# A change to a kernel

A Trainium2 kernel in Tile for eight cores. Each change is traced through the code before it is run; then its result is given, and at the end why.

## The inputs

From the reference program:

~~~python
kernel_name = 'mk_seq_preln_d1_jaxref_r8_e69fda'
_drawn_inputs = setup_float32
def setup_float32(seed: int=0):
    np.random.seed(seed)
    _w = jnp.asarray
    def _L0_attn_setup():
        import jax, jax.numpy as jnp
        import numpy as np
        B, S, D_IN, D_OUT = (4, 256, 256, 256)
        key = jax.random.key(0)
        k1, k2, k3, k4 = jax.random.split(key, 4)
        x = jax.random.normal(k1, (B, S, D_IN), dtype=jnp.float32)
        scale = 1.0 / np.sqrt(D_IN)
        Wq = jax.random.normal(k2, (D_IN, D_OUT), dtype=jnp.float32) * scale
        Wk = jax.random.normal(k3, (D_IN, D_OUT), dtype=jnp.float32) * scale
        Wv = jax.random.normal(k4, (D_IN, D_OUT), dtype=jnp.float32) * scale
        return {'x': x, 'Wq': Wq, 'Wk': Wk, 'Wv': Wv}
    _L0_attn_in = _L0_attn_setup()
    def _L0_ffn_setup():
        import jax, jax.numpy as jnp
        import numpy as np
        B, S, H = (4, 128, 256)
        E = 16
        K = 2
        I = 128
        N_SHARED = 2
        I_SHARED = I * N_SHARED
        RATIO = 0.1
        EPS = 1e-09
        def _swiglu(x, wg, wu, wd):
            return jax.nn.silu(x @ wg) * (x @ wu) @ wd
        key = jax.random.key(0)
        ks = jax.random.split(key, 9)
        scale = 0.02
        x = jax.random.normal(ks[0], (B, S, H), dtype=jnp.float32)
        centroids = jax.random.normal(ks[1], (E, H), dtype=jnp.float32)
        gate_bias = jnp.zeros((E,), dtype=jnp.float32)
        wg_s = jax.random.normal(ks[2], (H, I_SHARED), dtype=jnp.float32) * scale
        wu_s = jax.random.normal(ks[3], (H, I_SHARED), dtype=jnp.float32) * scale
        wd_s = jax.random.normal(ks[4], (I_SHARED, H), dtype=jnp.float32) * scale
        wg = jax.random.normal(ks[5], (E, H, I), dtype=jnp.float32) * scale
        wu = jax.random.normal(ks[6], (E, H, I), dtype=jnp.float32) * scale
        wd = jax.random.normal(ks[7], (E, I, H), dtype=jnp.float32) * scale
        return {'x': x, 'centroids': centroids, 'gate_bias': gate_bias, 'wg_s': wg_s, 'wu_s': wu_s, 'wd_s': wd_s, 'wg': wg, 'wu': wu, 'wd': wd}
    _L0_ffn_in = _L0_ffn_setup()
    _d = {'L0_attn_x': _L0_attn_in['x'], 'L0_attn_Wq': _L0_attn_in['Wq'], 'L0_attn_Wk': _L0_attn_in['Wk'], 'L0_attn_Wv': _L0_attn_in['Wv'], 'L0_ffn_centroids': _L0_ffn_in['centroids'], 'L0_ffn_gate_bias': _L0_ffn_in['gate_bias'], 'L0_ffn_wg_s': _L0_ffn_in['wg_s'], 'L0_ffn_wu_s': _L0_ffn_in['wu_s'], 'L0_ffn_wd_s': _L0_ffn_in['wd_s'], 'L0_ffn_wg': _L0_ffn_in['wg'], 'L0_ffn_wu': _L0_ffn_in['wu'], 'L0_ffn_wd': _L0_ffn_in['wd']}
    _x0 = _d['L0_attn_x']
    _d['L0_attn_x'] = jax.random.normal(jax.random.fold_in(jax.random.key(0), 1), (4, 512, 256), dtype=_x0.dtype)
    del _x0
    return _d
def setup_float32(seed=0):
    import zlib
    import numpy as np
    out = dict(_drawn_inputs(seed))
    spreads = {'L0_ffn_gate_bias': (0.0, 0.8)}
    factors = {'L0_ffn_centroids': 8.0,
     'L0_ffn_wg_s': 8.0,
     'L0_ffn_wu_s': 8.0,
     'L0_ffn_wd_s': 8.0,
     'L0_ffn_wg': 6.837,
     'L0_ffn_wu': 6.769,
     'L0_ffn_wd': 6.769}
    for name, (base, spread) in spreads.items():
        noise = np.random.default_rng([zlib.crc32(name.encode()), seed]).standard_normal(out[name].shape)
        drawn = base * np.exp(spread * noise) if base else spread * noise
        out[name] = jnp.asarray(drawn.astype(out[name].dtype))
    for name, factor in factors.items():
        out[name] = (out[name] * factor).astype(out[name].dtype)
    return out
def setup_inputs():
    return {k: jnp.asarray(v).astype(jnp.bfloat16) for k, v in setup_float32(0).items()}
~~~

## The kernel

This version passes the check below.

~~~python
import numpy as np
import ml_dtypes
from concourse import bass, mybir
from concourse.libnrt import (
    PhysicalAddress,
    get_dma_mask_from_physical,
    logical_to_physical_core_id,
)
from concourse.masks import make_identity
F32 = mybir.dt.float32
F16 = mybir.dt.float16
BF = mybir.dt.bfloat16
AF = mybir.ActivationFunctionType
ALU = mybir.AluOpType
AX = mybir.AxisListType
E_N = 16
EPS_LN = 1e-5
EPS_W = 1e-9
NODE = 128
ORDER = """
bn0:D w2:P twq:P ag0:D bn1:D ag1:D ra0:A rb0:A xn0:D ra1:A cwq:A bn3:D twk:P w5:P xt0:P
rb1:A bn2:D ag3:D cwk:A w2:P m0:P ag2:D rap:A rbp:A xn1:D cp0:D xt1:P cp1:A xn3:D xn2:D
m1:P mc1:A xt3:P xt2:P mc0:D w1:P q0:P sm0:P cp2:D cp3:A q1:P sm1:P qc0:A sc0:P mx0:D
qc1:A sc1:P ex0:A v0:P mx1:D ri0:D ct:P vc0:A cc:D pt0:P pc0:D v1:P av0:P x20:D ex1:A
ri1:D bs0:D ba0:D cs:P cd:A vc1:A w3:P pt1:P pc1:A w11:P av1:P la0:A lb0:A xa0:D xb0:D
st0:P lc0:A xh0:D ht0:P x21:D hc0:D w6:P g00:P xa1:D xb1:G lg0:P tl:A bs1:D ba1:D tm0:D
g03:P ve1:D pw1:G zz0:D az0:D sl0:A si00:A ge0:D gb0:G u00:P rr0:D sp0:G bi0:G st1:P
g01:P lc1:A g04:P si03:A lg1:P xh1:D ht1:P hu00:D dn00:P tp0:D tz0:D mr0:D tm1:D u01:P
af0:G se0:D we0:D hc1:A g13:P si01:A zz1:G az1:D sl1:A wr0:D mw0:G si04:A ge1:D mt0:P
mc_0:A md0a:S rr1:D g02:P si13:A u02:P si02:A hu01:D g14:P u14:P gb1:G sp1:G af1:G bi1:D
tp1:D si14:A tz1:D mr1:D se1:D we1:D wr1:D mw1:G hu02:D hm01:G mt1:P g10:P mc_1:A md1b:U
hu14:D u04:P hu04:D u13:P hu13:D si10:A g11:P z0:V si11:A md1a:Q u11:P hu11:D hm11:G
g12:P u03:P si12:A u12:P hm02:D dn02:P dn01:P hu03:D md0b:T hm04:D dn04:P hm03:D dn03:P
hu12:D hm12:D u10:P yy0:D dn12:P dn11:P hm14:D dn14:P hm13:D hu10:D fin0:G dn10:P dn13:P
yy1:D fin1:G
"""
def input_shard_spec():
    return {"L0_attn_x": (("core_a", "core_b"), None, None)}
def _mask_table():
    t = np.zeros((2, 128, 768), np.float32)
    q = np.arange(128)[:, None]
    for h in range(2):
        t[h, :, :256] = np.where(np.arange(256)[None, :] <= h * 128 + q, 0.0, -1e30)
        t[h, :, 256:] = np.where(
            np.arange(512)[None, :] <= (3 - h) * 128 + q, 0.0, -1e30
        )
    return t.astype(ml_dtypes.bfloat16)
def kernel(tc, ins, outs):
    nc = tc.nc
    pid = nc.partition_id()
    half = pid % 2
    V, S, G, T, SP = nc.vector, nc.scalar, nc.gpsimd, nc.tensor, nc.sync
    x_d = ins["L0_attn_x"]
    out_d = outs[0]
    groups = [list(range(8))]
    mask_dram = nc.inline_tensor(_mask_table(), name="causal_table")
    ET = mybir.EngineType
    with (
        tc.sbuf_pool(name="const", bufs=1) as cp,
        tc.sbuf_pool(name="work", bufs=1) as wp,
        tc.sbuf_pool(name="ring", bufs=3) as rp,
        tc.tile_pool(name="dram", bufs=1, space=bass.MemoryType.DRAM) as dp,
        tc.psum_pool(name="mm", bufs=4) as pmm,
        tc.psum_pool(name="tp", bufs=2) as ptp,
        tc.psum_pool(name="acc", bufs=2) as pacc,
    ):
        S.preload_act_table_set("natural_log_exp_and_others")
        x_sb = cp.tile([128, 4, 256], BF, name="x_sb")
        xr = x_d[0].rearrange("(t p) d -> p t d", p=128)
        wq_sb = cp.tile([128, 2, 256], BF, name="wq_sb")
        wk_sb = cp.tile([128, 2, 256], BF, name="wk_sb")
        wv_sb = cp.tile([128, 2, 256], BF, name="wv_sb")
        def rows2(w):
            return w.rearrange("(p c) d -> p c d", c=2)
        SP.dma_start(out=x_sb[:, 0:2], in_=xr[:, 0:2])
        S.dma_start(out=wq_sb[:], in_=rows2(ins["L0_attn_Wq"][:, :]))
        SP.dma_start(out=wk_sb[:], in_=rows2(ins["L0_attn_Wk"][:, :]))
        S.dma_start(out=x_sb[:, 2:4], in_=xr[:, 2:4])
        SP.dma_start(out=wv_sb[:], in_=rows2(ins["L0_attn_Wv"][:, :]))
        cmask = cp.tile([128, 768], BF, name="cmask")
        SP.dma_start(
            out=cmask[:], in_=mask_dram[bass.ds(half, 1)].rearrange("o p k -> p (o k)")
        )
        cen_sb = cp.tile([16, 256], BF, name="cen_sb")
        SP.dma_start(out=cen_sb[:], in_=ins["L0_ffn_centroids"][:, :])
        gb_sb = cp.tile([128, 16], BF, name="gb_sb")
        SP.dma_start(
            out=gb_sb[:], in_=ins["L0_ffn_gate_bias"][None, :].broadcast_to([128, 16])
        )
        wgs_sb = cp.tile([128, 2, 256], BF, name="wgs_sb")
        wus_sb = cp.tile([128, 2, 256], BF, name="wus_sb")
        wds_sb = cp.tile([128, 2, 256], BF, name="wds_sb")
        SP.dma_start(out=wgs_sb[:], in_=rows2(ins["L0_ffn_wg_s"][:, :]))
        SP.dma_start(out=wus_sb[:], in_=rows2(ins["L0_ffn_wu_s"][:, :]))
        wg_sb, wu_sb, wd_sb = [], [], []
        for g in range(4):
            wg_t = cp.tile([128, 4, 2, 128], BF, name=f"wg{g}")
            wu_t = cp.tile([128, 4, 2, 128], BF, name=f"wu{g}")
            es = slice(4 * g, 4 * g + 4)
            for t, k in ((wg_t, "L0_ffn_wg"), (wu_t, "L0_ffn_wu")):
                SP.dma_start(
                    out=t[:], in_=ins[k][es].rearrange("e (p c) i -> p e c i", c=2)
                )
            wg_sb.append(wg_t)
            wu_sb.append(wu_t)
            if g == 0:
                SP.dma_start(
                    out=wds_sb[:],
                    in_=ins["L0_ffn_wd_s"].rearrange("(k p) d -> p k d", p=128),
                )
            if g % 2 == 1:
                wd_t = cp.tile([128, 8, 256], BF, name=f"wd{g}")
                ed = slice(4 * g - 4, 4 * g + 4)
                SP.dma_start(
                    out=wd_t[:], in_=ins["L0_ffn_wd"][ed].rearrange("e i d -> i e d")
                )
                wd_sb.append(wd_t)
        idb = cp.tile([128, 128], BF, name="idb")
        idh = cp.tile([128, 128], F16, name="idh")
        eps_t = cp.tile([128, 1], F32, name="eps_t")
        nhalf = cp.tile([128, 1], F32, name="nhalf")
        junk = cp.tile([128, 128], BF, name="junk")
        recv = cp.tile([128, 2, 8, 256], BF, name="recv")
        w = pacc.tile([128, 128], F32, name="w_ps", tag="acc")
        def warm(n):
            for _ in range(n):
                T.matmul(w[:], junk[:], junk[:], start=True, stop=True)
        O = {}
        t_ = {}
        def put(n, f):
            O[n] = f
        def psum(pool, shape, dt, name):
            tag = {id(pmm): "mm", id(ptp): "tp", id(pacc): "acc"}[id(pool)]
            return pool.tile(shape, dt, name=name, tag=tag)
        def copy_on(e, o, i):
            if e == "A":
                S.copy(out=o, in_=i)
            else:
                V.tensor_copy(out=o, in_=i)
        def VG(e):
            return G if e == "G" else V
        def wt(name, shape, dt=F32):
            return wp.tile([128] + shape, dt, name=name)
        wT = {n: wt(n + "T", [2, 2, 128], BF) for n in ("wq", "wk")}
        m_sb = [wt(f"m_sb{c}", [2, 128], F16) for c in range(2)]
        def def_w(n, w):
            def tr(e):
                t = t_["t" + n] = psum(ptp, [128, 2, 2, 128], BF, "tw")
                for dc in range(2):
                    for ci in range(2):
                        T.transpose(
                            t[:, dc, ci, :], w[:, ci, dc * 128 : dc * 128 + 128], idb[:]
                        )
            put("t" + n, tr)
            put("c" + n, lambda e: copy_on(e, wT[n][:], t_["t" + n][:]))
        def_w("wq", wq_sb)
        def_w("wk", wk_sb)
        def def_m(ci):
            def mm(e):
                t = t_[f"m{ci}"] = psum(pmm, [128, 256], F32, "m_ps")
                for dc in range(2):
                    T.matmul(
                        t[:],
                        wT["wq"][:, dc, ci, :],
                        wT["wk"][:, dc, :, :],
                        start=dc == 0,
                        stop=dc == 1,
                    )
            put(f"m{ci}", mm)
            put(f"mc{ci}", lambda e: copy_on(e, m_sb[ci][:], t_[f"m{ci}"][:]))
        def_m(0)
        def_m(1)
        st = [wt(f"st{t}", [6]) for t in range(4)]
        mv = [wt(f"mv{p}", [2, 2]) for p in range(2)]
        rs = [wt(f"rs{p}", [2]) for p in range(2)]
        xn = [wt(f"xn{t}", [256], F16) for t in range(4)]
        xnT = wt("xnT", [2, 512], F16)
        v_sb = [wt(f"v_sb{p}", [2, 256], F16) for p in range(2)]
        def def_ln(t):
            p, i = t // 2, t % 2
            put(f"bn{t}", lambda e: V.bn_stats(out=st[t][:], in_=x_sb[:, t, :]))
            put(f"ag{t}", lambda e: V.bn_aggr(out=mv[p][:, i, :], in_=st[t][:]))
            put(
                f"xn{t}",
                lambda e: V.tensor_scalar(
                    out=xn[t][:],
                    in0=x_sb[:, t, :],
                    scalar1=mv[p][:, i, 0:1],
                    scalar2=rs[p][:, i : i + 1],
                    op0=ALU.subtract,
                    op1=ALU.mult,
                ),
            )
            def tr(e):
                x = t_[f"xt{t}"] = psum(ptp, [128, 2, 128], F16, "xt_ps")
                for c in range(2):
                    T.transpose(x[:, c, :], xn[t][:, c::2], idh[:])
            put(f"xt{t}", tr)
            put(
                f"cp{t}",
                lambda e: copy_on(
                    e, xnT[:, :, t * 128 : t * 128 + 128], t_[f"xt{t}"][:]
                ),
            )
        for t in range(4):
            def_ln(t)
        def def_pair(p):
            for key, sl_ in (("0", 0), ("1", 1)) if p == 0 else (("p", None),):
                cs_ = slice(0, 2) if sl_ is None else slice(sl_, sl_ + 1)
                def rab(key, cs_):
                    put(
                        "ra" + key,
                        lambda e: S.activation(
                            out=rs[p][:, cs_], in_=mv[p][:, cs_, 1], func=AF.Ln,
                            bias=eps_t[:],
                        ),
                    )
                    put(
                        "rb" + key,
                        lambda e: S.activation(
                            out=rs[p][:, cs_], in_=rs[p][:, cs_], func=AF.Exp, scale=-0.5
                        ),
                    )
                rab(key, cs_)
            def v(e):
                x = t_[f"v{p}"] = psum(pmm, [128, 2, 256], F32, "v_ps")
                for i in range(2):
                    t = 2 * p + i
                    for c in range(2):
                        T.matmul(
                            x[:, i, :],
                            xnT[:, c, t * 128 : t * 128 + 128],
                            wv_sb[:, c, :],
                            start=c == 0,
                            stop=c == 1,
                        )
            put(f"v{p}", v)
            put(f"vc{p}", lambda e: copy_on(e, v_sb[p][:], t_[f"v{p}"][:]))
        def_pair(0)
        def_pair(1)
        cT = wt("cT", [2, 16], BF)
        ones = wt("ones", [128], BF)
        csum = wt("csum", [16])
        def cen_t(e):
            x = t_["ct"] = psum(ptp, [128, 2, 16], BF, "cT_ps")
            for c in range(2):
                T.transpose(x[:, c, :], cen_sb[:, c::2], idb[0:16, 0:16])
        def cen_s(e):
            x = t_["cs"] = psum(ptp, [128, 16], F32, "cs_ps")
            for c in range(2):
                T.matmul(x[:], ones[:], cT[:, c, :], start=c == 0, stop=c == 1)
        put("ct", cen_t)
        put("cc", lambda e: copy_on(e, cT[:], t_["ct"][:]))
        put("cs", cen_s)
        put("cd", lambda e: S.mul(out=csum[:], in_=t_["cs"][:], mul=-1.0))
        put("tl", lambda e: S.preload_act_table_set("silu_and_others"))
        acc = [None] * 2
        left = [[], []]
        ys = [None] * 2
        mD_, mall_ = [None] * 2, [None] * 2
        def def_tile(j):
            nk = 256 if j == 0 else 512
            nb = nk // 128
            mo = 0 if j == 0 else 256
            tix = half if j == 0 else 3 - half
            qT = wt(f"qT{j}", [2, 128], F16)
            p_sb = wt(f"p_sb{j}", [nk], F16)
            pT = wt(f"pT{j}", [nb, 128], F16)
            nmx, sm, ri = wt(f"nmx{j}", [1]), wt(f"sm{j}", [1]), wt(f"ri{j}", [1])
            x2 = wt(f"x2_{j}", [256])
            def q(e):
                x = t_[f"q{j}"] = psum(pmm, [128, 2, 128], F32, "q_ps")
                for cj in range(2):
                    for ci in range(2):
                        T.matmul(
                            x[:, cj, :],
                            m_sb[ci][:, cj, :],
                            xnT[:, ci, bass.ds(tix * 128, 128)],
                            start=ci == 0,
                            stop=ci == 1,
                        )
            def qc(e):
                if e == "A":
                    S.mul(out=qT[:], in_=t_[f"q{j}"][:], mul=1.0 / 16.0)
                else:
                    V.tensor_scalar_mul(
                        out=qT[:], in0=t_[f"q{j}"][:], scalar1=1.0 / 16.0
                    )
            def smk(e):
                x = t_[f"s{j}"] = psum(pmm, [128, 512], F32, "s_ps")
                T.matmul(
                    x[:, 0:nk], idb[:], cmask[:, mo : mo + nk], start=True, stop=False
                )
            def sc(e):
                for c in range(2):
                    T.matmul(
                        t_[f"s{j}"][:, 0:nk],
                        qT[:, c, :],
                        xnT[:, c, 0:nk],
                        start=False,
                        stop=c == 1,
                    )
            put(f"q{j}", q)
            put(f"qc{j}", qc)
            put(f"sm{j}", smk)
            put(f"sc{j}", sc)
            put(
                f"mx{j}",
                lambda e: V.reduce_max(
                    out=nmx[:], in_=t_[f"s{j}"][:, 0:nk], axis=AX.X, negate=True
                ),
            )
            put(
                f"ex{j}",
                lambda e: S.activation(
                    out=p_sb[:],
                    in_=t_[f"s{j}"][:, 0:nk],
                    func=AF.Exp,
                    bias=nmx[:],
                    accum_out=sm[:],
                ),
            )
            def pt(e):
                x = t_[f"pt{j}"] = psum(ptp, [128, 4, 128], F16, "pt_ps")
                for b in range(nb):
                    T.transpose(x[:, b, :], p_sb[:, b * 128 : b * 128 + 128], idh[:])
            put(f"pt{j}", pt)
            put(f"pc{j}", lambda e: copy_on(e, pT[:], t_[f"pt{j}"][:, 0:nb, :]))
            put(f"ri{j}", lambda e: V.reciprocal(out=ri[:], in_=sm[:]))
            def av(e):
                x = t_[f"av{j}"] = psum(pmm, [128, 256], F32, "a_ps")
                for b in range(nb):
                    T.matmul(
                        x[:],
                        pT[:, b, :],
                        v_sb[b // 2][:, b % 2, :],
                        start=b == 0,
                        stop=b == nb - 1,
                    )
            put(f"av{j}", av)
            put(
                f"x2{j}",
                lambda e: V.scalar_tensor_tensor(
                    out=x2[:],
                    in0=t_[f"av{j}"][:],
                    scalar=ri[:],
                    in1=x_sb[:, bass.ds(tix, 1), :].rearrange("p o d -> p (o d)"),
                    op0=ALU.mult,
                    op1=ALU.add,
                ),
            )
            st2, mv2, rs2 = wt(f"st2_{j}", [6]), wt(f"mv2_{j}", [2]), wt(f"rs2_{j}", [1])
            ve = wt(f"ve{j}", [1])
            xh = wt(f"xh{j}", [256], F16)
            hT = wt(f"hT{j}", [2, 128], F16)
            put(f"bs{j}", lambda e: V.bn_stats(out=st2[:], in_=x2[:]))
            put(f"ba{j}", lambda e: V.bn_aggr(out=mv2[:], in_=st2[:]))
            put(
                f"la{j}",
                lambda e: S.activation(
                    out=rs2[:], in_=mv2[:, 1:2], func=AF.Ln, bias=eps_t[:]
                ),
            )
            put(
                f"lb{j}",
                lambda e: S.activation(out=rs2[:], in_=rs2[:], func=AF.Exp, scale=-0.5),
            )
            put(
                f"ve{j}",
                lambda e: V.tensor_scalar_add(
                    out=ve[:], in0=mv2[:, 1:2], scalar1=EPS_LN
                ),
            )
            put(
                f"pw{j}",
                lambda e: G.tensor_tensor(
                    out=rs2[:], in0=ve[:], in1=nhalf[:], op=ALU.pow
                ),
            )
            put(
                f"xh{j}",
                lambda e: V.tensor_scalar(
                    out=xh[:],
                    in0=x2[:],
                    scalar1=mv2[:, 0:1],
                    scalar2=rs2[:],
                    op0=ALU.subtract,
                    op1=ALU.mult,
                ),
            )
            def ht(e):
                x = t_[f"ht{j}"] = psum(ptp, [128, 2, 128], F16, "t2_ps")
                for c in range(2):
                    T.transpose(x[:, c, :], xh[:, c::2], idh[:])
            put(f"ht{j}", ht)
            put(f"hc{j}", lambda e: copy_on(e, hT[:], t_[f"ht{j}"][:]))
            xs = wt(f"xs{j}", [2, 256], BF)
            lT = wt(f"lT{j}", [4, 128], BF)
            put(f"xa{j}", lambda e: copy_on(e, xs[:, 0, :], x2[:]))
            put(
                f"xb{j}",
                lambda e: (G if e == "G" else V).tensor_sub(
                    out=xs[:, 1, :], in0=x2[:], in1=xs[:, 0, :]
                ),
            )
            def stt(e):
                x = t_[f"st{j}"] = psum(ptp, [128, 4, 128], BF, "t3_ps")
                for k in range(4):
                    T.transpose(x[:, k, :], xs[:, k // 2, k % 2 :: 2], idb[:])
            put(f"st{j}", stt)
            put(f"lc{j}", lambda e: copy_on(e, lT[:], t_[f"st{j}"][:]))
            def lg(e):
                x = t_[f"lg{j}"] = psum(ptp, [128, 16], F32, "l_ps")
                for k in range(4):
                    T.matmul(
                        x[:], lT[:, k, :], cT[:, k % 2, :], start=k == 0, stop=k == 3
                    )
            put(f"lg{j}", lg)
            ws = wt(f"ws{j}", [1])
            tm, zz, az, ge, geb, rr, sl, sp, bi, rp_ = (
                wt(f"{n}{j}", [16])
                for n in ("tm", "zz", "az", "ge", "geb", "rr", "sl", "sp", "bi", "rep")
            )
            aff, sel, wse = (wt(f"{n}{j}", [17]) for n in ("aff", "sel", "wse"))
            top = wt(f"top{j}", [8])
            m16 = wt(f"m16_{j}", [128], F16)
            def init(e):
                G.memset(aff[:, 16:17], EPS_W)
                G.memset(sel[:, 16:17], 1.0)
                G.memset(m16[:], 0.0)
            put(f"init{j}", init)
            put(
                f"tm{j}",
                lambda e: V.scalar_tensor_tensor(
                    out=tm[:], in0=csum[:], scalar=mv2[:, 0:1], in1=t_[f"lg{j}"][:],
                    op0=ALU.mult, op1=ALU.add,
                ),
            )
            put(
                f"zz{j}",
                lambda e: VG(e).tensor_scalar(
                    out=zz[:], in0=tm[:], scalar1=rs2[:], scalar2=1e-30,
                    op0=ALU.mult, op1=ALU.add,
                ),
            )
            put(
                f"az{j}",
                lambda e: V.scalar_tensor_tensor(
                    out=az[:], in0=zz[:], scalar=-1.0, in1=zz[:],
                    op0=ALU.mult, op1=ALU.max,
                ),
            )
            put(
                f"sl{j}",
                lambda e: S.activation(out=sl[:], in_=az[:], func=AF.Silu, scale=-1.0),
            )
            put(
                f"ge{j}",
                lambda e: VG(e).tensor_single_scalar(
                    out=ge[:], in_=zz[:], scalar=0.0, op=ALU.is_ge
                ),
            )
            put(f"gb{j}", lambda e: VG(e).tensor_add(out=geb[:], in0=ge[:], in1=gb_sb[:]))
            put(f"rr{j}", lambda e: V.reciprocal(out=rr[:], in_=zz[:]))
            put(f"sp{j}", lambda e: VG(e).tensor_mul(out=sp[:], in0=sl[:], in1=rr[:]))
            put(f"bi{j}", lambda e: VG(e).tensor_add(out=bi[:], in0=sp[:], in1=geb[:]))
            put(
                f"af{j}",
                lambda e: VG(e).tensor_add(out=aff[:, 0:16], in0=sp[:], in1=ge[:]),
            )
            put(f"tp{j}", lambda e: V.max(out=top[:], in_=bi[:]))
            put(f"tz{j}", lambda e: V.memset(top[:, 2:8], -3.0e38))
            put(
                f"mr{j}",
                lambda e: V.match_replace(
                    out=rp_[:], in_to_replace=top[:], in_values=bi[:], imm_value=-3.0e38
                ),
            )
            put(
                f"se{j}",
                lambda e: V.tensor_tensor(
                    out=sel[:, 0:16], in0=rp_[:], in1=bi[:], op=ALU.not_equal
                ),
            )
            put(
                f"we{j}",
                lambda e: V.scalar_tensor_tensor(
                    out=wse[:], in0=sel[:], scalar=1.0, in1=aff[:],
                    op0=ALU.mult, op1=ALU.mult, accum_out=ws[:],
                ),
            )
            put(f"wr{j}", lambda e: V.reciprocal(out=ws[:], in_=ws[:]))
            put(
                f"mw{j}",
                lambda e: VG(e).tensor_scalar_mul(
                    out=m16[:, 0:16], in0=wse[:, 0:16], scalar1=ws[:]
                ),
            )
            dma = f"md{j}a:" in ORDER
            if dma:
                mT = cp.tile([16, 128], BF, name=f"mT{j}")
                mD = dp.tile([16, 128], BF, name=f"mD{j}")
                mall = [wt(f"mall{j}{q}", [8, 128], BF) for q in range(2)]
                def mtr(e):
                    x = t_[f"mt{j}"] = psum(ptp, [128, 128], F16, "mt_ps")
                    T.transpose(x[:], m16[:], idh[:])
                mD_[j], mall_[j] = mD, mall
                def mread(jj, q):
                    SP.dma_start(
                        out=mall_[jj][q][:],
                        in_=mD_[jj][8 * q : 8 * q + 8, :][None].broadcast_to(
                            [128, 8, 128]
                        ),
                    )
                def mdma(e):
                    SP.dma_start(out=mD[:], in_=mT[:])
                    mread(0, j)
                    if j:
                        mread(1, 0)
                        mread(1, 1)
                put(f"mt{j}", mtr)
                put(f"mc_{j}", lambda e: copy_on(e, mT[:], t_[f"mt{j}"][0:16, :]))
                put(f"md{j}a", mdma)
                put(f"md{j}b", lambda e: None)
            def def_group(g):
                nu = 2 if g == 0 else 4
                k = f"{j}{g}"
                sg = wt(f"sg{k}", [nu, 128], BF)
                hu = wt(f"hu{k}", [nu, 128], BF)
                h = hu if g == 0 else wt(f"h{k}", [nu, 128], BF)
                left[j].append(g)
                def gate(key, wsh, we):
                    def f(e):
                        x = t_[key + k] = psum(pmm, [128, nu, 128], F32, key + "_ps")
                        for i in range(nu):
                            for c in range(2):
                                lw = (
                                    wsh[:, c, i * 128 : i * 128 + 128]
                                    if g == 0
                                    else we[g - 1][:, i, c, :]
                                )
                                T.matmul(
                                    x[:, i, :], lw, hT[:, c, :], start=c == 0, stop=c == 1
                                )
                    return f
                put("g" + k, gate("g", wgs_sb, wg_sb))
                put("u" + k, gate("u", wus_sb, wu_sb))
                put(
                    "si" + k,
                    lambda e: S.activation(out=sg[:], in_=t_["g" + k][:], func=AF.Silu),
                )
                def hum(e):
                    if g == 0:
                        V.scalar_tensor_tensor(
                            out=hu[:], in0=sg[:], scalar=0.1, in1=t_["u" + k][:],
                            op0=ALU.mult, op1=ALU.mult,
                        )
                    else:
                        V.tensor_mul(out=hu[:], in0=sg[:], in1=t_["u" + k][:])
                put("hu" + k, hum)
                if g:
                    ms = None if dma else wt(f"ms{k}", [4, 128], BF)
                    def mb(e):
                        x = t_["mb" + k] = psum(ptp, [128, 4, 128], F32, "mb_ps")
                        for i in range(4):
                            ee = 4 * (g - 1) + i
                            T.matmul(
                                x[:, i, :],
                                m16[:, ee : ee + 1].broadcast_to([128, 128]),
                                idh[:],
                                start=True,
                                stop=True,
                            )
                    put("mb" + k, mb)
                    put("ms" + k, lambda e: S.copy(out=ms[:], in_=t_["mb" + k][:]))
                    put(
                        "hm" + k,
                        lambda e: (G if e == "G" else V).tensor_mul(
                            out=h[:], in0=hu[:],
                            in1=mall[(g - 1) // 2][:, (4 * g - 4) % 8 : (4 * g - 4) % 8 + 4, :] if dma else ms[:],
                        ),
                    )
                    put(
                        "hd" + k,
                        lambda e: V.tensor_mul(
                            out=h[:], in0=hu[:], in1=t_["mb" + k][:]
                        ),
                    )
                def down(e):
                    first = len(left[j]) == 5
                    left[j].remove(g)
                    if first:
                        acc[j] = psum(pacc, [128, 256], F32, "o_ps")
                    for i in range(nu):
                        ee = 4 * (g - 1) + i
                        wdw = wds_sb[:, i, :] if g == 0 else wd_sb[ee // 8][:, ee % 8, :]
                        T.matmul(
                            acc[j][:],
                            h[:, i, :],
                            wdw,
                            start=first and i == 0,
                            stop=not left[j] and i == nu - 1,
                        )
                put("dn" + k, down)
            for g in range(5):
                def_group(g)
            def yy(e):
                ys[j] = wt(f"y{j}", [256], BF)
                V.tensor_add(out=ys[j][:], in0=acc[j][:], in1=x2[:])
            put(f"yy{j}", yy)
        def_tile(0)
        def_tile(1)
        def finish(j, cc):
            ov = out_d.rearrange("b (t p) d -> p b t d", p=128)
            for arm in tc.SwitchCoreId([ET.Pool, ET.SP]):
                par = arm.node_id_4 & 1
                lg = arm.logical % NODE
                lg0 = lg - lg % 8
                src = logical_to_physical_core_id(lg, par, trn_type="TRN2")
                dst = logical_to_physical_core_id(lg0, par, trn_type="TRN2")
                r = lg % 8
                pa = PhysicalAddress.from_phys(dst)
                if r:
                    cc.remote_dma(
                        recv[:, j, r if j == 0 else r ^ 1, :],
                        ys[j][:],
                        remote_sem=cc.sems[j],
                        pid=pa.pnc,
                        routing_id=arm.pa.rid,
                        dma_engine_mask=get_dma_mask_from_physical(src, dst),
                    )
                if r == 0:
                    if j == 0:
                        cc.wait_entry_barrier(synchronizes=[])
                    G.tensor_copy(out=recv[:, j, j, :], in_=ys[j][:])
                    tot = 0
                    for k in range(1, 8):
                        sk = logical_to_physical_core_id(lg0 + k, par, trn_type="TRN2")
                        tot += bin(get_dma_mask_from_physical(sk, dst)).count("1")
                    cc.wait_inc(cc.sems[j], tot, acquire=[recv[:, j]])
                    for t in range(2):
                        SP.dma_start(out=ov[:, :, 2 * j + t, :], in_=recv[:, j, t::2, :])
        with (
            tc.collective(replica_groups=groups, shared_outs=[recv[:]], sems=2) as cc,
            tc.manual_schedule(engines={ET.PE, ET.Activation, ET.DVE, ET.Pool, ET.SP}),
        ):
            V.memset(junk[:], 0.0)
            V.memset(eps_t[:], EPS_LN)
            make_identity(nc, idb[:])
            G.tensor_copy(out=idh[:], in_=idb[:])
            G.memset(nhalf[:], -0.5)
            G.memset(ones[:], 1.0)
            O["init0"]("G")
            O["init1"]("G")
            warm(20)
            for word in ORDER.split():
                n, e = word.split(":")
                if n in O:
                    O[n](e)
                elif n.startswith("fin"):
                    finish(int(n[3]), cc)
                else:
                    warm(int(n[1:]))
~~~

## The check

Each version is built for the chip and then run in the instruction-level simulator with its race detector on. The run must end, and the outputs must be finite and agree with the reference within bounds. A version can fail by a data race, a semaphore race, a deadlock, NaN or inf, wrong values, a read of memory that it has not written, or a refusal by the build. The simulator fills memory that was never written with NaN and refuses most reads of bytes that still belong to an earlier tile. Tile gives a tile its slot at its first write; tiles of one tag take their slots in the order in which the code first writes them, while other ready work may be reordered; a deadlock over slots is found when the kernel is built. The race detector takes semaphore waits and drains, with what follows from them, as order. Queue order serves between TensorE's matmuls and transposes, except in the row-tile case below; on another engine it does not order a compute instruction's write after an earlier compute instruction's read, whatever the distance. It also counts as data races, when nothing orders them, two engines on one PSUM bank and 32-partition quadrant, reads included; two matmuls from different row tiles of one tiling mode into one bank and quadrant; and two Pool instructions in which different Q7 cores both read or both write the same 16 partitions, the cores being counted from each operand's start partition. A wait on an engine's compute instruction covers its earlier compute instructions. Most reads of SBUF or PSUM bytes last written under another tensor's name are refused, padding included.

## Change 1, to the kernel above

~~~diff
--- before.py
+++ after.py
@@ -18,21 +18,21 @@
 EPS_W = 1e-9
 NODE = 128
 ORDER = """
-bn0:D w2:P twq:P ag0:D bn1:D ag1:D ra0:A rb0:A xn0:D ra1:A cwq:A bn3:D twk:P w5:P xt0:P
-rb1:A bn2:D ag3:D cwk:A w2:P m0:P ag2:D rap:A rbp:A xn1:D cp0:D xt1:P cp1:A xn3:D xn2:D
-m1:P mc1:A xt3:P xt2:P mc0:D w1:P q0:P sm0:P cp2:D cp3:A q1:P sm1:P qc0:A sc0:P mx0:D
-qc1:A sc1:P ex0:A v0:P mx1:D ri0:D ct:P vc0:A cc:D pt0:P pc0:D v1:P av0:P x20:D ex1:A
-ri1:D bs0:D ba0:D cs:P cd:A vc1:A w3:P pt1:P pc1:A w11:P av1:P la0:A lb0:A xa0:D xb0:D
-st0:P lc0:A xh0:D ht0:P x21:D hc0:D w6:P g00:P xa1:D xb1:G lg0:P tl:A bs1:D ba1:D tm0:D
-g03:P ve1:D pw1:G zz0:D az0:D sl0:A si00:A ge0:D gb0:G u00:P rr0:D sp0:G bi0:G st1:P
-g01:P lc1:A g04:P si03:A lg1:P xh1:D ht1:P hu00:D dn00:P tp0:D tz0:D mr0:D tm1:D u01:P
-af0:G se0:D we0:D hc1:A g13:P si01:A zz1:G az1:D sl1:A wr0:D mw0:G si04:A ge1:D mt0:P
-mc_0:A md0a:S rr1:D g02:P si13:A u02:P si02:A hu01:D g14:P u14:P gb1:G sp1:G af1:G bi1:D
-tp1:D si14:A tz1:D mr1:D se1:D we1:D wr1:D mw1:G hu02:D hm01:G mt1:P g10:P mc_1:A md1b:U
-hu14:D u04:P hu04:D u13:P hu13:D si10:A g11:P z0:V si11:A md1a:Q u11:P hu11:D hm11:G
-g12:P u03:P si12:A u12:P hm02:D dn02:P dn01:P hu03:D md0b:T hm04:D dn04:P hm03:D dn03:P
-hu12:D hm12:D u10:P yy0:D dn12:P dn11:P hm14:D dn14:P hm13:D hu10:D fin0:G dn10:P dn13:P
-yy1:D fin1:G
+bn0:D ag0:D bn1:D ag1:D w2:P twq:P cwq:D ra0:A rb0:A bn2:D twk:P cwk:A bn3:D xn0:D ra1:A
+rb1:A w6:P m1:P ag2:D ag3:D rap:A xn1:D xt0:P cp0:D mc1:A rbp:A m0:P mc0:A xt1:P cp1:D
+xn3:D ct:P cc:A w2:P q0:P xn2:D xt3:P sm0:P cp3:D xt2:P cp2:D qc0:A w1:P sc0:P mx0:D
+ex0:A q1:P qc1:D dh0:D es0:D dl0:D v0:P vc0:A sm1:P sc1:P mx1:D ri0:D pt0a:P pt0b:P
+pc0a:A w1:P xd0:P av0a:P pc0b:A av0b:P bs0:D ex1:A xa0:D v1:P vc1:A cs:P cd:A ba0:D
+la0:A lb0:A xb0:D w3:P pt1:P w4:P st0:P pc1:D x20:A av1:P lc0:A xh0:D ri1:D x21:D ht0:P
+lg0:P tm0:D xa1:D hc0:A zz0:G ge0:G gb0:G tl:A w4:P g03:P bs1:D xb1:D az0:D ba1:D ve1:D
+pw1:G g02:P rr0:D sl0:A sp0:D bi0:G si03:A st1:P lc1:D g00:P xh1:D si00:A si02:A g04:P
+lg1:P af0:G g01:P si04:A tp0:D tm1:D tz0:D mr0:D se0:D ht1:P hc1:A zz1:G u04:P az1:D
+we0:D ge1:G sl1:A rr1:D u00:P wr0:D sp1:G g12:P mw0:G si01:A gb1:D bi1:G mt0:P af1:G
+hu04:D tp1:D tz1:D mr1:D g11:P u01:P hu00:D se1:D mc_0:A we1:D wr1:D mw1:D hu01:D si12:A
+dn00:P si11:A u11:P hu11:D mt1:P mc_1:A g13:P si13:A z0:V md0a:S md0b:T u12:P hu12:D
+u03:P u02:P u13:P hu03:D hm03:G hu02:D hm02:D g10:P g14:P u14:P hm01:D dn02:P dn01:P
+hm04:D dn04:P hu13:D dn03:P md1a:Q hm12:D dn12:P si10:A u10:P hm11:G dn11:P si14:A
+hu14:D yy0:D md1b:U hm13:D dn13:P hm14:D dn14:P hu10:D dn10:P yy1:D fin0:G fin1:G
 """
 def input_shard_spec():
     return {"L0_attn_x": (("core_a", "core_b"), None, None)}
@@ -320,45 +320,104 @@
                     accum_out=sm[:],
                 ),
             )
-            def pt(e):
-                x = t_[f"pt{j}"] = psum(ptp, [128, 4, 128], F16, "pt_ps")
-                for b in range(nb):
-                    T.transpose(x[:, b, :], p_sb[:, b * 128 : b * 128 + 128], idh[:])
-            put(f"pt{j}", pt)
-            put(f"pc{j}", lambda e: copy_on(e, pT[:], t_[f"pt{j}"][:, 0:nb, :]))
+            fused = j == 0
             put(f"ri{j}", lambda e: V.reciprocal(out=ri[:], in_=sm[:]))
-            def av(e):
-                x = t_[f"av{j}"] = psum(pmm, [128, 256], F32, "a_ps")
-                for b in range(nb):
-                    T.matmul(
-                        x[:],
-                        pT[:, b, :],
-                        v_sb[b // 2][:, b % 2, :],
-                        start=b == 0,
-                        stop=b == nb - 1,
-                    )
-            put(f"av{j}", av)
-            put(
-                f"x2{j}",
-                lambda e: V.scalar_tensor_tensor(
-                    out=x2[:],
-                    in0=t_[f"av{j}"][:],
-                    scalar=ri[:],
-                    in1=x_sb[:, bass.ds(tix, 1), :].rearrange("p o d -> p (o d)"),
-                    op0=ALU.mult,
-                    op1=ALU.add,
-                ),
-            )
+            if fused:
+                pTb = [wt(f"pT{j}{b}", [128], F16) for b in range(nb)]
+                dh, dl, es = wt(f"dh{j}", [128], F16), wt(f"dl{j}", [128], F16), wt(f"es{j}", [1])
+                def def_b(b):
+                    c = "ab"[b]
+                    def pt(e):
+                        x = t_[f"pt{j}{c}"] = psum(ptp, [128, 128], F16, "pt_ps")
+                        T.transpose(x[:], p_sb[:, b * 128 : b * 128 + 128], idh[:])
+                    put(f"pt{j}{c}", pt)
+                    put(f"pc{j}{c}", lambda e: copy_on(e, pTb[b][:], t_[f"pt{j}{c}"][:]))
+                    put(
+                        f"av{j}{c}",
+                        lambda e: T.matmul(
+                            t_[f"av{j}"][:],
+                            pTb[b][:],
+                            v_sb[0][:, b, :],
+                            start=False,
+                            stop=b == nb - 1,
+                        ),
+                    )
+                def_b(0)
+                def_b(1)
+                def xd(e):
+                    x = t_[f"av{j}"] = psum(pmm, [128, 256], F32, "a_ps")
+                    for i, d in enumerate((dh, dl)):
+                        T.matmul(
+                            x[:],
+                            d[:],
+                            x_sb[:, bass.ds(tix, 1), :].rearrange("p o d -> p (o d)"),
+                            start=i == 0,
+                            stop=False,
+                        )
+                put(f"dh{j}", lambda e: V.tensor_scalar_mul(out=dh[:], in0=idh[:], scalar1=sm[:]))
+                put(
+                    f"dl{j}",
+                    lambda e: V.scalar_tensor_tensor(
+                        out=dl[:], in0=idh[:], scalar=sm[:], in1=dh[:],
+                        op0=ALU.mult, op1=ALU.subtract,
+                    ),
+                )
+                put(
+                    f"es{j}",
+                    lambda e: V.scalar_tensor_tensor(
+                        out=es[:], in0=sm[:], scalar=EPS_LN, in1=sm[:],
+                        op0=ALU.mult, op1=ALU.mult,
+                    ),
+                )
+                put(f"xd{j}", xd)
+                def x2f(e):
+                    if e == "A":
+                        S.mul(out=x2[:], in_=t_[f"av{j}"][:], mul=ri[:])
+                    else:
+                        V.tensor_scalar_mul(out=x2[:], in0=t_[f"av{j}"][:], scalar1=ri[:])
+                put(f"x2{j}", x2f)
+            else:
+                def pt(e):
+                    x = t_[f"pt{j}"] = psum(ptp, [128, 4, 128], F16, "pt_ps")
+                    for b in range(nb):
+                        T.transpose(x[:, b, :], p_sb[:, b * 128 : b * 128 + 128], idh[:])
+                put(f"pt{j}", pt)
+                put(f"pc{j}", lambda e: copy_on(e, pT[:], t_[f"pt{j}"][:, 0:nb, :]))
+                def av(e):
+                    x = t_[f"av{j}"] = psum(pmm, [128, 256], F32, "a_ps")
+                    for b in range(nb):
+                        T.matmul(
+                            x[:],
+                            pT[:, b, :],
+                            v_sb[b // 2][:, b % 2, :],
+                            start=b == 0,
+                            stop=b == nb - 1,
+                        )
+                put(f"av{j}", av)
+                put(
+                    f"x2{j}",
+                    lambda e: V.scalar_tensor_tensor(
+                        out=x2[:],
+                        in0=t_[f"av{j}"][:],
+                        scalar=ri[:],
+                        in1=x_sb[:, bass.ds(tix, 1), :].rearrange("p o d -> p (o d)"),
+                        op0=ALU.mult,
+                        op1=ALU.add,
+                    ),
+                )
+            def xsrc():
+                return t_[f"av{j}"] if fused else x2
             st2, mv2, rs2 = wt(f"st2_{j}", [6]), wt(f"mv2_{j}", [2]), wt(f"rs2_{j}", [1])
             ve = wt(f"ve{j}", [1])
             xh = wt(f"xh{j}", [256], F16)
             hT = wt(f"hT{j}", [2, 128], F16)
-            put(f"bs{j}", lambda e: V.bn_stats(out=st2[:], in_=x2[:]))
+            put(f"bs{j}", lambda e: V.bn_stats(out=st2[:], in_=xsrc()[:]))
             put(f"ba{j}", lambda e: V.bn_aggr(out=mv2[:], in_=st2[:]))
             put(
                 f"la{j}",
                 lambda e: S.activation(
-                    out=rs2[:], in_=mv2[:, 1:2], func=AF.Ln, bias=eps_t[:]
+                    out=rs2[:], in_=mv2[:, 1:2], func=AF.Ln,
+                    bias=es[:] if fused else eps_t[:],
                 ),
             )
             put(
@@ -381,7 +440,7 @@
                 f"xh{j}",
                 lambda e: V.tensor_scalar(
                     out=xh[:],
-                    in0=x2[:],
+                    in0=xsrc()[:],
                     scalar1=mv2[:, 0:1],
                     scalar2=rs2[:],
                     op0=ALU.subtract,
@@ -396,11 +455,11 @@
             put(f"hc{j}", lambda e: copy_on(e, hT[:], t_[f"ht{j}"][:]))
             xs = wt(f"xs{j}", [2, 256], BF)
             lT = wt(f"lT{j}", [4, 128], BF)
-            put(f"xa{j}", lambda e: copy_on(e, xs[:, 0, :], x2[:]))
+            put(f"xa{j}", lambda e: copy_on(e, xs[:, 0, :], xsrc()[:]))
             put(
                 f"xb{j}",
                 lambda e: (G if e == "G" else V).tensor_sub(
-                    out=xs[:, 1, :], in0=x2[:], in1=xs[:, 0, :]
+                    out=xs[:, 1, :], in0=xsrc()[:], in1=xs[:, 0, :]
                 ),
             )
             def stt(e):
~~~

### Trace

1. Hunks in order.
 - `ORDER` is rewritten, moving every word: slot turns of tags `mm` (4 banks), `tp` (2), `acc` (2), and the places of `md0a`, `md1a` and the `hm` words.
 - Tile 0 gets `fused`: new SBUF tiles `pTb` x2, `dh`, `dl` [128,128] F16 and `es` [128,1]; PSUM tiles `pt0a`, `pt0b` (tag `tp`); and `av0` (tag `mm`), a group of four matmuls.
 - `x20` becomes a scale by `ri`. Tile 1 keeps its old path.
 - `xsrc()` gives PSUM `av0` to `bs0`, `xh0`, `xa0`, `xb0`. `la0` takes bias `es`.
 - `mdma`, `mread`, `def_group` and `finish` are not altered.

2. Is the fused arithmetic right? `xd0` computes diag(sm)·x as `dh` plus `dl`, and `av0a`, `av0b` add p·v, giving sm·x2. The mean scales by sm and the variance by sm². `es` = (sm·1e-5)·sm, so `rs2` = rs/sm. `xh0` = (x'−mean')·rs2 is the old value. `lg0` and `csum·mean'` both carry sm, and `zz0` multiplies by rs2, so the factor cancels. `yy0` reads `x2`, which `x20` scales back by `ri`. Since p ≤ 1 and a row has at most 256 terms, sm ≤ 256 fits F16. Values agree.

3. Operand legality of the new instructions. `xd0` has an F16 stationary and a BF moving operand. The v matmul already pairs F16 `xnT` with BF `wv_sb`, so the pairing builds. `bs0`, `xh0` and `xa0` take one PSUM input each. `xb0:D` takes PSUM in0 and SBUF in1, which is one PSUM tensor as the Trainium skill's PSUM page allows; it is on D, not G. `x20:A` is an ACT read with a per-partition scale, a form ACTIVATE has. `dl0` has two SBUF inputs, both starting at partition 0.

4. Accumulation bits of `av0`. `start=i == 0` on the `dh` matmul clears the bank; `dl`, `av0a` and `av0b` have `start=False` and the same 256 columns. No other tile shares this bank. The order on P is `xd0`, `av0a`, `av0b`, and `b == nb - 1` stops at b=1. One whole group, so nothing is lost.

5. Producers before `xd0`: `ex0:A` writes `p_sb` and `sm`, then `dh0`, `es0`, `dl0`, `vc0`, `pt0a`, `pt0b`, `pc0a`. `av0b` follows `pc0b`. `m1` follows `cwq` and `cwk`; `q0` follows `mc1`, `mc0`, `cp0`, `cp1`, and reads tile half ≤ 1. `xn3` follows `rap` and `rbp`. `sc1` follows `cp3`, `cp2`. All of these names are written first.

6. Slots of `tp`, two of them. `twq`/`cwq`, `twk`/`cwk`, `xt0`/`cp0`, `xt1`/`cp1`, `ct`/`cc`, `xt3`/`cp3`, `xt2`/`cp2` go one at a time. Then `pt0a` and `pt0b` make two, released by `pc0a`, `pc0b` before `cs`. `pt1` and `st0` are two, released by `pc1`, `lc0`. `ht0` and `lg0` are two, released by `tm0`, `hc0` before `st1`. `lg1` is read by `tm1` before `ht1`. `mt0` is read by `mc_0` before `mt1`. Never a third.

7. Slots of `mm`, four of them. In the middle: `s1`, `av0`, `v1` are three live. Later `g01`, `u04`, `u00`, `g12` are four; `si01` and `hu04` free two before `g11`, `u01`. Late: `u13`, `g10`, `g14`, `u14` are four, and `hu13` and `si10` come before `u10`. The count never reaches five. In `acc`, the warm tile and `acc[0]` share the two slots; the last warm (`w4`) precedes `dn00`, long before `dn12` opens `acc[1]`.

8. Now the mask rows. The writer is
`def mread(jj, q): SP.dma_start(out=mall_[jj][q][:], ...)`, called from `mdma` as `mread(0, j)`, and `if j:` also `mread(1, 0)`, `mread(1, 1)`.
 - `md0a` (j=0): writes `mD0`, then `mread(0, 0)` fills `mall_[0][0]`, experts 0 to 7.
 - `md1a` (j=1): writes `mD1`, then `mread(0, 1)` fills `mall_[0][1]`, experts 8 to 15 of tile 0, and both halves of tile 1.
 - `md0b` is `lambda e: None`; `md1b` emits nothing either.

9. Which word reads which half? `hm` uses `mall[(g - 1) // 2]`. For g=1,2 the index is 0; for g=3,4 it is 1. So `hm03` and `hm04` read `mall_[0][1]`, whose only writer is `md1a`.
 The old order had `md1a:Q` ahead of `hm02`, and `hm04:D`, `hm03:D` after that. The new order reads: `md0a:S md0b:T ... hu03:D hm03:G hu02:D hm02:D ... hm01:D ... hm04:D dn04:P hu13:D dn03:P md1a:Q`. Both `hm03:G` and `hm04:D` are emitted before `md1a`.

10. Could anything order the DMA ahead of those reads? Dependencies follow the traced order of accesses, so `hm03` has no earlier writer to wait for; the later `mread(0, 1)` would instead be held behind that read. `mall` is created by `wt(f"mall{j}{q}", ...)` in a bufs=1 pool, with no memset. Nothing else writes `mall01`. The suspicion stands on every schedule: `hm03` multiplies `hu03` by bytes that were never written.

11. The remaining `hm` words: `hm02`, `hm01` use `mall_[0][0]` after `md0a`, which follows `mc_0`. `hm12`, `hm11`, `hm13`, `hm14` all follow `md1a`, and `mc_1` precedes it. Each `dn` follows its `hm` (`dn00` and `dn10` follow `hu00` and `hu10`), five `dn` per tile. `fin0` and `fin1` follow `yy0` and `yy1`.

12. Weighing: the fused arithmetic, the PSUM group and the slot turns hold. The certain fault is `hm03:G` (then `hm04:D`) reading `mall_[0][1]` ahead of its only writer in `md1a`. It should be met as a read of never-written memory, before NaN could reach an output; a builder complaint over a tile with no first write is the lesser alternative.

Verdict before the run: it reads memory that it has not written, or goes out of bounds (chance of passing: 3 in 100).

### Result

The version read memory that it had not written, or went out of bounds.

~~~text
concourse.bass_interp.WorkerFailure: Worker process crashed during simulation: 1 (exit code 1), 2 (exit code 1), 3 (exit code 1), 4 (exit code 1), 5 (exit code 1), 6 (exit code 1), 7 (exit code 1), 8 (exit code 1)
Worker 1 raised RuntimeError: Attempt to read data for sbuf tensor mall01_231 (id: 90) accessed memory that's uninitialized
(The other workers' errors are in this exception's `raised`, and on stderr.)
~~~

## Trying a fix

Steps 8 to 10 found this fault. The `mall01` of the message is `mall_[0][1]`, read by `hm03:G` and `hm04:D` ahead of `mread(0, 1)` in `md1a:Q`. A repair must issue that read from `md0a:S`; moving `md1a:Q` earlier would rearrange the new `ORDER`.

~~~diff
--- before.py
+++ after.py
@@ -574,8 +574,6 @@
                 def mdma(e):
                     SP.dma_start(out=mD[:], in_=mT[:])
-                    mread(0, j)
-                    if j:
-                        mread(1, 0)
-                        mread(1, 1)
+                    mread(j, 0)
+                    mread(j, 1)
                 put(f"mt{j}", mtr)
                 put(f"mc_{j}", lambda e: copy_on(e, mT[:], t_[f"mt{j}"][0:16, :]))
~~~

`md0a:S` now fills both halves of `mall_[0]` before the first `hm` word, and `md1a:Q` fills both halves of `mall_[1]` before `hm12:D`. Each half is still written once, so no tile, slot or byte is added, and `mD` is written ahead of both reads. The remaining risk is a fault that the early stop hid, such as the values of the fused path or the two adjacent `finish` calls; a recount of the slots and producers finds none. Chance of passing: 88 in 100.

The patched version passed the check.

The run confirms the cure, though not on a chip: both halves of `mall_[0]` are loaded before any reader, and the new `ORDER` and the fused path stand. "must issue that read from `md0a:S`" is too strong: `md0b:T` also precedes `hm03:G`, and a body of `mread(j, 1)` for the `b` words would serve too. The patch gives up no part of the change and adds no wait between the tiles.

## Why change 1 failed

The rule comes from the check: no read of memory that was never written. Dependencies follow the traced accesses, so a writer traced after its reader cannot supply the data; it can only be held behind that read. Before the change the order alone protected these lines, with `md1a:Q` standing ahead of `hm04:D` and `hm03:D`. By the code a chip would multiply tile 0's experts 8 to 15 by leftover SBUF bytes, so harm is expected; not run.

The trace in hindsight. The forecast was right, and steps 8 to 10 decided it.

Step 7 is false in "`s1`, `av0`, `v1` are three live": `ex1:A`, the last reader of `s1`, stands before `v1:P`, so two are live. The peak of four is right. Step 1 is false in "moving every word": `bn0:D` stays first.

The result settles the doubt of step 10 and, in step 12, the choice of an uninitialised read over a builder complaint. The patched version, which leaves the fused attention code and the new `ORDER` alone and passes, bears out steps 2 to 4 and the finding of steps 6 and 7 that the slot turns hold.

To carry over. When an issue-order list is rewritten, find for each reader the word whose body really writes its buffer. Names such as `md0b` may emit nothing, while another tile's word does the load.
